# A change to a kernel

A Trainium2 kernel in raw Bass. Each change is traced through the code before it is run; then its result is given, and at the end why.

## The inputs

The reference program's inputs, by name, type and shape:

~~~text
L0_attn_a_x: float32 [32, 256, 128]
L0_attn_a_W_qkv: float32 [384, 128]
L0_attn_a_proj: float32 [16, 8, 128]
L0_attn_a_W_out: float32 [128, 128]
L0_attn_a_b_out: float32 [128]
L0_attn_b_wq: float32 [128, 128]
L0_attn_b_wk: float32 [128, 128]
L0_attn_b_wv: float32 [128, 256]
L0_attn_b_wg: float32 [128, 256]
L0_attn_b_wo: float32 [256, 128]
L0_ffn_wg_red: float32 [16, 128]
L0_ffn_wg: float32 [8, 16]
L0_ffn_w1: float32 [8, 128, 512]
L0_ffn_b1: float32 [8, 512]
L0_ffn_w2: float32 [8, 512, 128]
L0_ffn_b2: float32 [8, 128]
~~~

## The kernel

This version passes the check below. Parts that the changes do not touch are left out, as marked.

~~~python
from contextlib import ExitStack, contextmanager
import numpy as np
import concourse.bass as bass
from concourse import mybir
F32 = mybir.dt.float32
BF16 = mybir.dt.bfloat16
I32 = mybir.dt.int32
ALU = mybir.AluOpType
ACT = mybir.ActivationFunctionType
AX = mybir.AxisListType.X
ds = bass.ds
P = 128
NB = 32
TPB = 2
NT = NB * TPB
D = 128
EPS = 1e-5
H, HD, F = 16, 8, 128
KVW = HD + 1
CT = 32
U = 16
E, HID, GD = 8, 512, 16
HC = HID // P
HT = NT // 2
# ... lines 25 to 30 left out
RH, KD, VD = 8, 16, 256
# ... lines 32 to 56 left out
def known(b):
    return isinstance(b, int)
def build(nc, ap, out):
# ... lines 60 to 64 left out
    with ctx:
        bank = [ctx.enter_context(nc.psum_tensor(f"bank{i}", [P, 512], F32)) for i in range(8)]
# ... lines 67 to 70 left out
        buf = dict(
            bank=bank, xs=xs, xn_all=xn_all, ident=ident, next_stats=next_stats,
            xn=sb("xn", [P, TPB, D]), xnT=sb("xnT", [P, TPB * P]),
            stats=sb("stats", [P, TPB, 6]), both=sb("both", [P, TPB, 2]),
            diff=sb("diff", [P, TPB]), sq=sb("sq", [P, TPB]), mean=sb("mean", [P, TPB]), quarter=sb("quarter", [P, HT]),
            var=sb("var", [P, TPB]), rstd=sb("rstd", [P, TPB]), mhalf=sb("mhalf", [P, HT]),
# ... lines 77 to 89 left out
        with ExitStack() as c:
            shapes = dict(w4=[P, 4, D], wv=[P, VD], wgate=[P, VD], wo=[P, 2, D], tab=[P, 4, 256], tri=[P, P], quads=[P, 4],
                          octs=[P, RH])
            const = {n: c.enter_context(nc.sbuf_tensor(n, shape, F32)) for n, shape in shapes.items()}
# ... lines 94 to 102 left out
    bank = buf["bank"]
# ... lines 104 to 150 left out
            nc.tensor.matmul(bank[1][:, 0:E], wgr[:], wgT[:], start=True, stop=True).then_inc(pe_g, 1)
def stats_for_experts(nc, buf, b):
# ... lines 153 to 160 stand in the diff
        nc, buf = self.nc, self.buf
# ... lines 162 to 181 stand in the diff
        if not known(b) or b > 0:
# ... lines 183 to 195 stand in the diff
        last.then_inc(self.done, 1)
def load_bulk(sp, ap, buf, moe, bulk, part):
# ... lines 198 to 203 left out
    if part == 2:
        sp.dma_start(moe["U128"][:], ap["before"]).then_inc(bulk["w"], 16)
        sp.dma_start(moe["w2s"][:], ap["w2"]).then_inc(bulk["w"], 16)
        sp.dma_start(moe["b2bc"][:], ap["b2"].to_broadcast([P, E * D])).then_inc(bulk["w"], 16)
# ... lines 208 to 211 left out
def linear_attention(nc, ap, buf, moe, bulk, sem):
    bank, ident, xs = buf["bank"], buf["ident"], buf["xs"]
    RING, KV_BANK, AT_BANK, BT_BANK, MISC = bank[0:4], bank[4], bank[5], bank[6], bank[7]
    v_ps = AT_BANK[:, 0:TPB * D].rearrange("p (t h c) -> p t h c", t=TPB, h=H)
# ... lines 216 to 222 stand in the diff
        "xnT_ps", "xnT_sb", "qk_ps", "qk_sb", "rest", "mid", "lo"))
    stored, stacked = [S("stored0"), S("stored1")], [S("stacked0"), S("stacked1")]
    v_done, v_sb, feat, neg_act, neg_dve, expd, phi = (S(n) for n in (
        "v_ps", "v_sb", "feature", "neg_act", "neg_dve", "exp", "phi"))
    kv_done, kvT_sb, kvb_done, kv_sb, at_done, at_sb, bt_done, an_step, an_done = (S(n) for n in (
        "kv_ps", "kvT_sb", "kvb_ps", "kv_sb", "at_ps", "at_sb", "bt_ps", "an_step", "an"))
    anT_ps, anT_sb, y_done, biased, x_added = (S(n) for n in ("anT_ps", "anT_sb", "y_ps", "biased", "x_added"))
    bounce = nc.dram_tensor("a_bounce", (2, P, 3, 2, 256), BF16).ap()
    p_bounce = nc.dram_tensor("a_proj_bounce", (P, 3, F), BF16).ap()
    with ExitStack() as c:
# ... lines 233 to 237 left out
        qk, rest = sb("qk", [P, 2, 256]), sb("rest", [P, 2, 256])
        parts = sb("parts", [P, 3, 2, 256], BF16)
# ... lines 240 to 243 left out
        kphi, qphi = sb("kphi", [P, 8, 512]), sb("qphi", [P, 8, 512])
        kvS = sb("kvS", [P, H, CT])
        atS = sb("atS", [P, 2, 512])
        den, rec = sb("den", [P, TPB, H // 2]), sb("rec", [P, TPB, H // 2])
        an, anT = sb("an", [P, TPB, D]), sb("anT", [P, TPB * P])
# ... lines 249 to 257 left out
        def known(b):
            return isinstance(b, int)
        def holds(b, more):
            return not known(b) or b + more < NB
# ... lines 262 to 296 left out
        def _(pool):
            nc.gpsimd.memset(pstk[:], 0.0).then_inc(p_zero, 1)
# ... lines 299 to 307 stand in the diff
                pool.wait_ge(ln.done, b + 1)
                nc.gpsimd.tensor_tensor(xs[:, ds(2 * b, 2), :], xs[:, ds(2 * b, 2), :],
# ... lines 310 to 317 stand in the diff
            pool.wait_ge(ld, 64)
            ln.root(pool, 0)
            ln.scale_on_pool(pool, 0, xnT_ps)
# ... lines 321 to 327 stand in the diff
            def norm_transposes(b):
                pe.wait_ge(ln.done, b + 1)
                if not known(b) or b >= 1:
                    pe.wait_ge(qk_sb, 2 * b)
                if not known(b) or b >= 4:
                    pe.wait_ge(x_added, b - 3)
                for t in range(TPB):
                    last = nc.tensor.transpose(MISC[:, t * P:(t + 1) * P], buf["xn"][:, t, :], ident[:])
                last.then_inc(xnT_ps, 1)
# ... lines 337 to 348 left out
            def feature(b, p, s):
# ... lines 350 to 353 left out
                for j in range(2):
                    dst = RING[s % 4][:, j * 256:(j + 1) * 256]
# ... lines 356 to 375 left out
            def kv_transposes(b):
                pe.wait_ge(kvT_sb, b + 1)
                if not known(b) or b > 0:
                    pe.wait_ge(an_done, 2 * b)
# ... lines 380 to 396 stand in the diff
                if half:
                    pe.wait_ge(an_done, 2 * b + 1)
                for t in range(TPB):
                    for g in range(2):
                        last = nc.tensor.transpose(BT_BANK[:, (2 * t + g) * P:(2 * t + g + 1) * P],
                                                   atS[:, half, g * 256 + t * P:g * 256 + (t + 1) * P], ident[:])
                last.then_inc(bt_done, 1)
            def an_transposes(b):
                pe.wait_ge(an_done, 2 * b + 2)
                pe.wait_ge(qk_sb, 2 * (b + 4) if holds(b, 3) else 2 * NB)
# ... lines 407 to 409 left out
            def project(b):
                pe.wait_ge(anT_sb, b + 1)
                for t in range(TPB):
                    last = nc.tensor.matmul(y_ps[:, t, :], anT[:, t * P:(t + 1) * P], wout[:], start=True, stop=True)
                last.then_inc(y_done, 1)
            def body(b, p):
# ... lines 416 to 431 stand in the diff
                        back_transposes(b - 1, 1)
                    if s == 11 and before:
                        an_transposes(b - 1)
                    if s == 12 and holds(b, 2):
                        values(b + 2)
                    if s == 13:
# ... lines 438 to 445 stand in the diff
                norm_transposes(b)
                queries_keys(b, 0)
                queries_keys(b, 1)
                if b:
                    pe.wait_ge(v_sb, b)
                values(b)
# ... lines 452 to 462 stand in the diff
        @block.scalar
        def _(act):
            def copy_xnT(b):
# ... lines 466 to 468 left out
                nc.scalar.copy(buf["xnT"][:], MISC[:, 0:256]).then_inc(xnT_sb, 1)
            def copy_qk(b, p):
# ... lines 471 to 473 left out
                nc.scalar.copy(qk[:], MISC[:].rearrange("p (s n) -> p s n", s=2)).then_inc(qk_sb, 1)
            def high(b, p):
# ... lines 476 to 484 stand in the diff
                    act.wait_ge(kv_done, 4 * (b - 1))
                nc.scalar.copy(v32[:, p, :, :, 0:HD], v_ps).then_inc(v_sb, 1)
            def copy_kvT(b):
# ... lines 488 to 494 stand in the diff
                nc.scalar.copy(anT[:], MISC[:, 0:256]).then_inc(anT_sb, 1)
            def negative(b, s):
                act.wait_ge(feat, U * b + s + 1)
                nc.scalar.activation(neg[:, s % 4, :], RING[s % 4][:], ACT.Relu, scale=-1.0).then_inc(neg_act, 1)
            def exponential(b, s):
                if s % 2 == 0 or s == 9:
                    act.wait_ge(neg_act, (U // 2 + 1) * b + s // 2 + (2 if s >= 9 else 1))
                else:
                    act.wait_ge(neg_dve, (U // 2 - 1) * b + s // 2 + (0 if s > 9 else 1))
                nc.scalar.activation(ex[:, s % 4, :], neg[:, s % 4, :], ACT.Exp,
                                     scale=-1.0 if s % 2 == 0 or s == 9 else 1.0).then_inc(expd, 1)
            def body(b, p):
                before = not known(b) or b > 0
                for s in range(U):
# ... lines 509 to 514 left out
                    if s == 1 and holds(b, 2):
                        copy_xnT(b + 2)
                    if s == 3 and before:
                        copy_at(b - 1, 0)
                    if s == 4 and holds(b, 2):
                        copy_qk(b + 2, p)
                    if s == 5 and holds(b, 2):
# ... lines 522 to 529 stand in the diff
                        copy_kvT(b)
                    if s == 13 and holds(b, 2):
# ... lines 532 to 534 left out
            nc.scalar.copy(p_parts[:, 0], proj[:]).then_inc(p_split, 1)
            act.wait_ge(p_split, 2)
            nc.scalar.copy(p_parts[:, 1], p_rest[:]).then_inc(p_split, 1)
            for b in range(2):
# ... lines 539 to 545 stand in the diff
            exponential(b, U - 1)
# ... lines 547 to 550 left out
        def _(dve):
            def xn(t):
                return buf["xn"][:, t, :]
            def normalised(b):
                if not known(b) or b > 0:
                    dve.wait_ge(xnT_ps, b)
                ln.scale(dve, b, xn)
            def negative(b, s):
                dve.wait_ge(feat, U * b + s + 1)
                nc.vector.tensor_scalar_min(neg[:, s % 4, :], RING[s % 4][:], 0.0).then_inc(neg_dve, 1)
            def features(b, s):
                dve.wait_ge(expd, U * b + s + 1)
                if s < 8:
                    if not known(b) or b > 0:
                        dve.wait_ge(kv_done, 4 * b - 4 + s // 2 + 1)
                    dst = kphi[:, s, :]
# ... lines 567 to 591 stand in the diff
                nc.vector.tensor_tensor(xs[:, ds(2 * b, 2), :], y_ps, xs[:, ds(2 * b, 2), :],
                                        ALU.add).then_inc(x_added, 1)
            def body(b, p):
                before = not known(b) or b > 0
                for s in range(U):
# ... lines 597 to 600 left out
                    elif before:
                        features(b - 1, U - 2 + s)
                    if s == 6 and before:
                        normalise(b - 1, 0)
# ... lines 605 to 611 stand in the diff
                    if s == 13:
                        copy_kv(b)
                    if s == 15 and (not known(b) or b >= 2):
                        dve.wait_ge(x_added, b - 1)
# ... lines 616 to 621 stand in the diff
            dve.wait_ge(init, 1)
            dve.wait_ge(p_split, 1)
            nc.vector.tensor_tensor(p_rest[:], proj[:], p_parts[:, 0], ALU.subtract).then_inc(p_split, 1)
# ... lines 625 to 631 stand in the diff
            features(b, U - 2)
            features(b, U - 1)
            normalise(b, 0)
            normalise(b, 1)
            add(b)
            dve.wait_ge(x_added, NB)
            for b in (NB - 2, NB - 1):
# ... lines 639 to 646 left out
def expert_layer(nc, ap, buf, moe, sem, tag, const=None, out=None):
    back = NT if out is not None else HT
    bank, ident, xs, xn_all = buf["bank"], buf["ident"], buf["xs"], buf["xn_all"]
    S = lambda n: sem(f"{tag}_{n}")
    stat, power, normed = S("ln_stat"), S("ln_power"), S("normed")
    xnT_ps, xnT_sb, kept, lg_ps = S("xnT_ps"), S("xnT_sb"), S("kept"), S("logit_ps")
# ... lines 653 to 655 left out
    wl, xl, st = [S(f"ld_w{p}") for p in range(4)], [S(f"ld_x{p}") for p in range(4)], [S(f"st_y{p}") for p in range(4)]
    gat = [S(f"gather{i}") for i in range(8)]
    xT_ps, xT_sb, h_ps, h_sb, y_ps_done, y_sb = (S(n) for n in ("xT_ps", "xT_sb", "h_ps", "h_sb", "y_ps", "y_sb"))
    x_added, out_st, const_ld = S("x_added"), S("store_out"), S("ld_next")
    with ExitStack() as c:
        def sb(name, shape, dt=F32):
            return c.enter_context(nc.sbuf_tensor(f"{tag}_{name}", shape, dt))
        stats, both = buf["next_stats"], sb("both", [P, NT, 2])
        diff, sq, mean, var, rstd = (sb(n, [P, NT]) for n in ("diff", "sq", "mean", "var", "rstd"))
# ... lines 665 to 985 left out
def retention(nc, ap, buf, moe, const, sem):
    bank, ident, xs = buf["bank"], buf["ident"], buf["xs"]
    T_BANK, Q_BANK, VG_BANK = bank[0], bank[1], bank[2]
    S_BANK, D_BANK, O_BANK, OB_BANK = bank[3:5], bank[5], bank[6], bank[7]
    S = lambda n: sem(f"r_{n}")
    ln = Norm(nc, buf, sem, "r")
    fetched = [S(f"fetched{i}") for i in range(4)]
    xnT_ps, xnT_sb, a_ps, b_ps, v_ps, g_ps, v_sb, g_sb = (S(n) for n in (
        "xnT_ps", "xnT_sb", "a_ps", "b_ps", "v_ps", "g_ps", "v_sb", "g_sb"))
    turned, rotated, summed, prod_done, hi_done, rest_done, mid_done, lo_done = (S(n) for n in (
# ... lines 996 to 999 left out
    oT_sb, sq_sb, o_back, small_ps, small_step, ms_sb, root, gf_done, gated = (S(n) for n in (
        "oT_sb", "sq_sb", "o_back", "small_ps", "small_step", "ms_sb", "root", "gf", "gated"))
    gT_ps, gT_sb, y_ps, x_added = (S(n) for n in ("gT_ps", "gT_sb", "y_ps", "x_added"))
    bounce = nc.dram_tensor("r_bounce", (2, P, 3, 2, 256), BF16).ap()
    with ExitStack() as c:
        def sb(name, shape, dt=F32):
            return c.enter_context(nc.sbuf_tensor("r_" + name, shape, dt))
        w4, wv, wg, wo, tab, tri, quads, pairs = (const[n] for n in (
            "w4", "wv", "wgate", "wo", "tab", "tri", "quads", "octs"))
        xnT = sb("xnT", [P, 2, 256])
        r1, r2 = sb("r1", [P, 2, 256]), sb("r2", [P, 2, 256])
        qk, rest = sb("qk", [P, 2, 256]), sb("rest", [P, 2, 256])
        kcum, prod = sb("kcum", [P, 256]), sb("prod", [P, 2, 256])
        parts = sb("parts", [P, 3, 2, 256], BF16)
        stk = sb("stk", [NTERM * KD, 2, 2, RH, 256], BF16)
        v32, gate = sb("v32", [P, 2, TPB, RH, RHD]), sb("gate", [P, 2, TPB * RH, RHD])
        sT = sb("sT", [P, RH, SC])
        oTs, oSq = sb("oTs", [P, 512]), sb("oSq", [P, 512])
# ... lines 1018 to 1024 stand in the diff
            for b in range(FETCH_ROUNDS):
                body(b, b % 2)
            with eng.Fori(FETCH_ROUNDS // 2, NB // 2 - 2) as i:
                body(2 * i, 0)
                body(2 * i + 1, 1)
            for b in range(NB - 4, NB):
                body(b, b % 2)
        def known(b):
            return isinstance(b, int)
        def holds(b, more):
            return not known(b) or b + more < NB
        def after(b, n=0):
            return not known(b) or b > n
# ... lines 1038 to 1055 left out
        def _(pool):
            def rest_of(b):
                pool.wait_ge(hi_done, b + 1)
                nc.gpsimd.tensor_tensor(rest[:], qk[:], parts[:, 0], ALU.subtract).then_inc(rest_done, 1)
# ... lines 1060 to 1064 left out
            def low(b):
                pool.wait_ge(mid_done, b + 1)
                nc.gpsimd.tensor_tensor(parts[:, 2], rest[:], parts[:, 1], ALU.subtract).then_inc(lo_done, 1)
            def head_gates(b, p):
                pool.wait_ge(ms_sb, b + 1)
                nc.gpsimd.tensor_tensor(fac[:], ms[:], buf["mhalf"][:, 0:TPB * RH], ALU.pow).then_inc(root, 1)
                pool.wait_ge(root, b + 1)
                pool.wait_ge(g_sb, b + 1)
                if after(b):
                    pool.wait_ge(gated, b)
                nc.gpsimd.tensor_tensor(gf[:], gate[:, p], fac[:, :, None].to_broadcast([P, TPB * RH, RHD]),
                                        ALU.mult).then_inc(gf_done, 1)
            def fetch(first, count):
# ... lines 1078 to 1091 stand in the diff
            for b in range(2):
                ln.root(pool, b + 1)
                rest_of(b)
# ... lines 1095 to 1098 left out
            head_gates(NB - 1, 1)
        @block.tensor
        def _(pe):
            def norm_transposes(b, p):
# ... lines 1103 to 1111 stand in the diff
                    last = nc.tensor.transpose(T_BANK[:, t * P:(t + 1) * P], buf["xn"][:, t, :], ident[:])
                last.then_inc(xnT_ps, 1)
            def project(b, p, half):
                if half == 0:
                    pe.wait_ge(xnT_sb, b + 1)
                if half or after(b):
                    pe.wait_ge(turned, 2 * b + half)
                for side in range(2):
                    last = nc.tensor.matmul(Q_BANK[:, side * 256:(side + 1) * 256], w4[:, 2 * half + side, :],
# ... lines 1121 to 1130 stand in the diff
                last.then_inc(g_ps, 1)
# ... lines 1132 to 1138 stand in the diff
                last.then_inc(v_ps, 1)
            def scores(b, p, u):
                if u == 0:
                    pe.wait_ge(stacked[p], 16 * 2 * NTERM * ((b - p) // 2 + 1) if known(b) else 16 * NTERM * (b - p + 2))
                if after(b) or u >= 2:
# ... lines 1144 to 1157 left out
            def outputs(b, p, q):
                pe.wait_ge(off_sb, 4 * b + 2 * q + 2)
                pe.wait_ge(second_sb, 2 * b + q + 1)
                if q == 0:
                    pe.wait_ge(v_sb, b + 1)
                    if after(b):
                        pe.wait_ge(sq_sb, b)
                for r in range(4):
                    nc.tensor.matmul(O_BANK[RHD * r:RHD * (r + 1), q * 256:(q + 1) * 256], v32[:, p, 0, 4 * q + r, :],
                                     sT[:, 4 * q + r, 0:256], start=True, stop=False)
                for r in range(4):
                    last = nc.tensor.matmul(O_BANK[RHD * r:RHD * (r + 1), q * 256 + P:(q + 1) * 256], v32[:, p, 1, 4 * q + r, :],
                                            sT[:, 4 * q + r, 256:SC], start=False, stop=True)
                last.then_inc(o_ps, 1)
            def back_transposes(b):
                pe.wait_ge(oT_sb, b + 1)
                if after(b):
                    pe.wait_ge(gated, b)
                for t in range(TPB):
                    for q in range(2):
                        last = nc.tensor.transpose(OB_BANK[:, (2 * t + q) * P:(2 * t + q + 1) * P],
                                                   oTs[:, q * 256 + t * P:q * 256 + (t + 1) * P], ident[:])
# ... lines 1180 to 1195 stand in the diff
                pe.wait_ge(gated, b + 1)
                pe.wait_ge(xnT_sb, b + 4 if not known(b) or b + 4 <= NB else NB)
                for t in range(TPB):
                    for k in range(2):
                        last = nc.tensor.transpose(T_BANK[:, (2 * t + k) * P:(2 * t + k + 1) * P],
                                                   on[:, t, k * P:(k + 1) * P], ident[:])
# ... lines 1202 to 1208 stand in the diff
                                                wo[:, k, :], start=(k == 0), stop=(k == 1))
# ... lines 1210 to 1248 stand in the diff
            def copy_xnT(b, p):
                act.wait_ge(xnT_ps, b + 1)
                if not known(b) or b >= 2:
                    act.wait_ge(g_ps, b - 1)
                nc.scalar.copy(xnT[:, p, :], T_BANK[:, 0:256]).then_inc(xnT_sb, 1)
            def copy_v(b, p):
# ... lines 1255 to 1257 left out
                nc.scalar.copy(v32[:, p], VG_BANK[:].rearrange("p (t h c) -> p t h c", t=TPB, h=RH)).then_inc(v_sb, 1)
            def silu_g(b, p):
                act.wait_ge(g_ps, b + 1)
                if not known(b) or b >= 2:
                    act.wait_ge(gf_done, b - 1)
                nc.scalar.activation(gate[:, p], VG_BANK[:].rearrange("p (k c) -> p k c", c=RHD), ACT.Silu).then_inc(g_sb, 1)
            def high(b, p):
                act.wait_ge(rotated, b + 1)
                if after(b):
                    act.wait_ge(stored[1 - p], 8 * (b + p))
                nc.scalar.copy(parts[:, 0], qk[:]).then_inc(hi_done, 1)
            def middle(b):
                act.wait_ge(rest_done, b + 1)
                nc.scalar.copy(parts[:, 1], rest[:]).then_inc(mid_done, 1)
            def off_diagonal(b, u):
                act.wait_ge(first_sb, 4 * b + u + 1)
                nc.scalar.copy(sT[:, 2 * u:2 * u + 2, P:256],
                               S_BANK[u % 2][:].rearrange("p (h n) -> p h n", h=2)[:, :, P:256]).then_inc(off_sb, 1)
            def copy_oT(b):
                act.wait_ge(o_ps, 2 * b + 2)
                if after(b):
                    act.wait_ge(o_back, b)
                nc.scalar.copy(oTs[:], O_BANK[:]).then_inc(oT_sb, 1)
            def squares(b):
                if after(b):
                    act.wait_ge(small_ps, b + 1)
                nc.scalar.activation(oSq[:], O_BANK[:], ACT.Square).then_inc(sq_sb, 1)
            def copy_onT(b):
                act.wait_ge(gT_ps, b + 1)
                if after(b):
# ... lines 1288 to 1319 stand in the diff
            def xn(t):
                return buf["xn"][:, t, :]
            def normalised(b):
# ... lines 1323 to 1339 stand in the diff
            def first_diagonal(b, u):
                dve.wait_ge(s_ps, 4 * b + u + 1)
                if after(b):
                    dve.wait_ge(o_ps, 2 * b - 1 + u // 2)
                nc.vector.tensor_tensor(sT[:, 2 * u:2 * u + 2, 0:P],
                                        S_BANK[u % 2][:].rearrange("p (h n) -> p h n", h=2)[:, :, 0:P],
                                        tri[:, None, :].to_broadcast([P, 2, P]), ALU.mult).then_inc(first_sb, 1)
            def second_diagonal(b, q):
                dve.wait_ge(d_ps, 2 * b + q + 1)
                nc.vector.tensor_tensor(sT[:, 4 * q:4 * q + 4, 256:SC], D_BANK[:].rearrange("p (h n) -> p h n", h=4),
                                        tri[:, None, :].to_broadcast([P, 4, P]), ALU.mult).then_inc(second_sb, 1)
            def mean_square(b, p):
                dve.wait_ge(small_ps, b + 2)
                if after(b):
                    dve.wait_ge(root, b)
                nc.vector.tensor_tensor(ms[:], MS, d2[:, p, :], ALU.add).then_inc(ms_sb, 1)
            def denominators(b, p):
                dve.wait_ge(small_ps, b + 1)
                nc.vector.tensor_copy(dn[:], DEN).then_inc(small_step, 1)
                dve.wait_ge(small_step, 2 * b + 1)
                nc.vector.scalar_tensor_tensor(dn[:], dn[:], EPS, dn[:], ALU.mult, ALU.mult).then_inc(small_step, 1)
                dve.wait_ge(small_step, 2 * b + 2)
                nc.vector.tensor_scalar(d2[:, p, :], dn[:], EPS, None, ALU.max)
            def scale_heads(b):
                dve.wait_ge(o_back, b + 1)
                dve.wait_ge(gf_done, b + 1)
                if after(b):
                    dve.wait_ge(gT_ps, b)
                nc.vector.tensor_tensor(on[:].rearrange("p t c -> p (t c)"), OB_BANK[:],
                                        gf[:].rearrange("p k c -> p (k c)"), ALU.mult).then_inc(gated, 1)
            def add_fetched(k):
                dve.wait_ge(fetched[k], 128)
# ... lines 1372 to 1403 stand in the diff
                    add_fetched(3)
            ln.stats(dve, 0)
# ... lines 1406 to 1419 stand in the diff
    S = TPB * P
    angle = np.repeat(f(1.0) / f(10000.0) ** np.linspace(0.0, 1.0, KD // 2, dtype=f), 2).astype(f)
# ... lines 1422 to 1428 left out
    diff = idx[:, None] - idx[None, :]
# ... lines 1430 to 1433 left out
    tab = np.stack([c * row, c * scale * col, s * row, s * scale * col], 1).astype(f)
    quads = np.kron(np.eye(4), np.ones((RHD, 1))) / RHD
    octs = np.kron(np.eye(RH), np.ones((KD, 1)))
    return dict(
        tab=tab, tri=np.triu(np.ones((P, P), f)), quads=quads.astype(f), octs=octs.astype(f),
# ... lines 1439 to 1465 left out
~~~

## The check

Each version is built for the chip and then run in the instruction-level simulator with its race detector on. The run must end, and the outputs must be finite and agree with the reference within bounds. A version can fail by a data race, a semaphore race, a deadlock, NaN or inf, wrong values, a read of memory that it has not written, or a refusal by the build. The simulator fills memory that was never written with NaN and refuses most reads of bytes that still belong to an earlier tile.

## Change 1, to the kernel above

~~~diff
--- before.py
+++ after.py
@@ -153,8 +153,9 @@
     for t in range(TPB):
         nc.vector.bn_stats(buf["next_stats"][:, 2 * b + t, :], buf["xs"][:, 2 * b + t, :])
 class Norm:
-    def __init__(self, nc, buf, sem, tag):
-        self.nc, self.buf = nc, buf
+    def __init__(self, nc, buf, sem, tag, sums_on_pool=False):
+        self.nc, self.buf, self.sums_on_pool = nc, buf, sums_on_pool
+        self.stats_in, self.steps = (2, 8) if sums_on_pool else (4, 6)
         self.stat, self.power, self.done = sem(f"{tag}_ln_stat"), sem(f"{tag}_ln_power"), sem(f"{tag}_ln_done")
         self.centred = sem(f"{tag}_ln_centred")
     def stats(self, dve, b):
@@ -162,20 +163,29 @@
         for t in range(TPB):
             nc.vector.bn_stats(buf["stats"][:, t, :], buf["xs"][:, 2 * b + t, :]).then_inc(self.stat, 1)
         st = buf["stats"][:].rearrange("p t (o c) -> p t o c", o=2)
+        if self.sums_on_pool:
+            return
         dve.wait_ge(self.stat, 4 * b + 2)
         nc.vector.tensor_tensor(buf["both"][:], st[:, :, 0, 1:3], st[:, :, 1, 1:3], ALU.add).then_inc(self.stat, 1)
         nc.vector.tensor_tensor(buf["diff"][:], st[:, :, 0, 1], st[:, :, 1, 1], ALU.subtract).then_inc(self.stat, 1)
     def root(self, pool, b):
         nc, buf = self.nc, self.buf
-        pool.wait_ge(self.stat, 4 * b + 4)
+        pool.wait_ge(self.stat, self.stats_in * (b + 1))
+        n = self.steps * b
+        if self.sums_on_pool:
+            st = buf["stats"][:].rearrange("p t (o c) -> p t o c", o=2)
+            nc.gpsimd.tensor_tensor(buf["both"][:], st[:, :, 0, 1:3], st[:, :, 1, 1:3], ALU.add).then_inc(self.power, 1)
+            nc.gpsimd.tensor_tensor(buf["diff"][:], st[:, :, 0, 1], st[:, :, 1, 1], ALU.subtract).then_inc(self.power, 1)
+            n = n + 2
+            pool.wait_ge(self.power, n)
         nc.gpsimd.tensor_tensor(buf["sq"][:], buf["diff"][:], buf["diff"][:], ALU.mult).then_inc(self.power, 1)
         nc.gpsimd.tensor_scalar(buf["mean"][:], buf["both"][:, :, 0], 0.5, 0.0, ALU.mult, ALU.add).then_inc(self.power, 1)
         nc.gpsimd.tensor_scalar(buf["var"][:], buf["both"][:, :, 1], 1.0 / D, EPS, ALU.mult, ALU.add).then_inc(self.power, 1)
-        pool.wait_ge(self.power, 6 * b + 1)
+        pool.wait_ge(self.power, n + 1)
         nc.gpsimd.tensor_tensor(buf["sq"][:], buf["sq"][:], buf["quarter"][:, 0:TPB], ALU.mult).then_inc(self.power, 1)
-        pool.wait_ge(self.power, 6 * b + 4)
+        pool.wait_ge(self.power, n + 4)
         nc.gpsimd.tensor_tensor(buf["var"][:], buf["var"][:], buf["sq"][:], ALU.add).then_inc(self.power, 1)
-        pool.wait_ge(self.power, 6 * b + 5)
+        pool.wait_ge(self.power, n + 5)
         nc.gpsimd.tensor_tensor(buf["rstd"][:], buf["var"][:], buf["mhalf"][:, 0:TPB], ALU.pow).then_inc(self.power, 1)
     def scale_on_pool(self, pool, b, used):
         nc, buf = self.nc, self.buf
@@ -183,13 +193,13 @@
             pool.wait_ge(used, b)
         nc.gpsimd.tensor_tensor(buf["xn"][:], buf["xs"][:, ds(2 * b, 2), :],
                                 buf["mean"][:, :, None].to_broadcast([P, TPB, D]), ALU.subtract).then_inc(self.centred, 1)
-        pool.wait_ge(self.power, 6 * b + 6)
+        pool.wait_ge(self.power, self.steps * (b + 1))
         pool.wait_ge(self.centred, b + 1)
         nc.gpsimd.tensor_tensor(buf["xn"][:], buf["xn"][:],
                                 buf["rstd"][:, :, None].to_broadcast([P, TPB, D]), ALU.mult).then_inc(self.done, 1)
     def scale(self, dve, b, dst):
         nc, buf = self.nc, self.buf
-        dve.wait_ge(self.power, 6 * b + 6)
+        dve.wait_ge(self.power, self.steps * (b + 1))
         for t in range(TPB):
             last = nc.vector.tensor_scalar(dst(t), buf["xs"][:, 2 * b + t, :], buf["mean"][:, t:t + 1],
                                            buf["rstd"][:, t:t + 1], ALU.subtract, ALU.mult)
@@ -216,7 +226,7 @@
     back = BT_BANK[:].rearrange("p (t h c) -> p t h c", t=TPB, c=CT)
     y_ps = MISC[:, 0:TPB * D].rearrange("p (t c) -> p t c", t=TPB)
     S = lambda n: sem(f"a_{n}")
-    ln = Norm(nc, buf, sem, "a")
+    ln = Norm(nc, buf, sem, "a", sums_on_pool=True)
     ld, init, v_zero, p_split, p_stored, p_zero, p_stacked = (S(n) for n in (
         "ld", "init", "v_zero", "p_split", "p_stored", "p_zero", "p_stacked"))
     xnT_ps, xnT_sb, qk_ps, qk_sb, rest_done, mid_done, lo_done = (S(n) for n in (
@@ -299,9 +309,12 @@
             nc.gpsimd.memset(v32[:, :, :, :, HD:CT], 0.0).then_inc(v_zero, 1)
             pool.wait_ge(v_zero, 1)
             nc.gpsimd.memset(v32[:, :, :, :, HD:HD + 1], 1.0).then_inc(init, 1)
-            def split(b):
+            def rest_of(b):
                 pool.wait_ge(qk_sb, 2 * b + 2)
                 nc.gpsimd.tensor_tensor(rest[:], qk[:], parts[:, 0], ALU.subtract).then_inc(rest_done, 1)
+                pool.wait_ge(rest_done, b + 1)
+            def lower_parts(b):
+                nc.gpsimd.tensor_scalar(parts[:, 1], rest[:], 1.0, 0.0, ALU.mult, ALU.add).then_inc(mid_done, 1)
                 pool.wait_ge(mid_done, b + 1)
                 nc.gpsimd.tensor_tensor(parts[:, 2], rest[:], parts[:, 1], ALU.subtract).then_inc(lo_done, 1)
             def add_bias(b):
@@ -310,8 +323,10 @@
                                         bout[:, None, :].to_broadcast([P, TPB, D]), ALU.add).then_inc(biased, 1)
             def body(b, p):
                 if holds(b, 2):
-                    split(b + 2)
+                    rest_of(b + 2)
                 add_bias(b)
+                if holds(b, 2):
+                    lower_parts(b + 2)
                 if holds(b, 3):
                     ln.root(pool, b + 3)
                     ln.scale_on_pool(pool, b + 3, xnT_ps)
@@ -321,7 +336,8 @@
             for b in range(2):
                 ln.root(pool, b + 1)
                 ln.scale_on_pool(pool, b + 1, xnT_ps)
-                split(b)
+                rest_of(b)
+                lower_parts(b)
             rounds(pool, body)
         @block.tensor
         def _(pe):
@@ -380,17 +396,17 @@
                 for g in range(4):
                     last = nc.tensor.transpose(BT_BANK[:, g * P:(g + 1) * P], kvT[:, g * F:(g + 1) * F], ident[:])
                 last.then_inc(kvb_done, 1)
-            def attend(b, w):
-                pe.wait_ge(phi, U * b + 8 + w + 1)
-                if w == 0:
+            def attend(b, k):
+                pe.wait_ge(phi, U * b + 8 + 2 * k + 2)
+                if k == 0:
                     pe.wait_ge(kv_sb, b + 1)
                     pe.wait_ge(v_sb, b + 3 if holds(b, 2) else NB)
-                if w == 4:
+                if k == 2:
                     pe.wait_ge(at_sb, 2 * b + 1)
-                for j in range(2):
-                    r, g = 2 * (w % 2) + j, (w // 2) % 2
-                    last = nc.tensor.matmul(AT_BANK[CT * r:CT * (r + 1), g * 256:(g + 1) * 256], kvS[:, 2 * w + j, :],
-                                            qphi[:, w, j * 256:(j + 1) * 256], start=True, stop=True)
+                g = k % 2
+                for r in range(4):
+                    last = nc.tensor.matmul(AT_BANK[CT * r:CT * (r + 1), g * 256:(g + 1) * 256], kvS[:, 4 * k + r, :],
+                                            qphi[:, 2 * k + r // 2, r % 2 * 256:(r % 2 + 1) * 256], start=True, stop=True)
                 last.then_inc(at_done, 1)
             def back_transposes(b, half):
                 pe.wait_ge(at_sb, 2 * b + half + 1)
@@ -416,16 +432,16 @@
                 before = not known(b) or b > 0
                 for s in range(U):
                     feature(b, p, s)
-                    if s < 3 and before:
-                        attend(b - 1, s + 1)
+                    if s in (0, 2) and before:
+                        attend(b - 1, s // 2)
                     if s == 0 and holds(b, 2):
                         norm_transposes(b + 2)
                     if s in (2, 3) and holds(b, 2):
                         queries_keys(b + 2, s - 2)
                     if s == 5 and before:
                         back_transposes(b - 1, 0)
-                    if 4 <= s <= 7 and before:
-                        attend(b - 1, s)
+                    if s in (5, 7) and before:
+                        attend(b - 1, (s - 1) // 2)
                     if s in (5, 7, 9, 11):
                         key_value(b, p, (s - 5) // 2)
                     if s == 8 and before:
@@ -438,8 +454,6 @@
                         if before:
                             project(b - 1)
                         kv_transposes(b)
-                    if s == 15:
-                        attend(b, 0)
             pe.wait_ge(ld, 64)
             pe.wait_ge(init, 1)
             for b in range(2):
@@ -452,11 +466,11 @@
             pe.wait_ge(p_stacked, 16 * 2 * NTERM)
             rounds(pe, body)
             b = NB - 1
-            for w in range(1, 4):
-                attend(b, w)
+            for k in range(2):
+                attend(b, k)
             back_transposes(b, 0)
-            for w in range(4, 8):
-                attend(b, w)
+            for k in range(2, 4):
+                attend(b, k)
             back_transposes(b, 1)
             an_transposes(b)
             project(b)
@@ -476,9 +490,6 @@
                 if not known(b) or b > 0:
                     act.wait_ge(stored[1 - p], 8 * (b + p))
                 nc.scalar.copy(parts[:, 0], MISC[:].rearrange("p (s n) -> p s n", s=2)).then_inc(qk_sb, 1)
-            def middle(b):
-                act.wait_ge(rest_done, b + 1)
-                nc.scalar.copy(parts[:, 1], rest[:]).then_inc(mid_done, 1)
             def copy_v(b, p):
                 act.wait_ge(v_done, b + 1)
                 if not known(b) or b >= 2:
@@ -488,7 +499,7 @@
                 act.wait_ge(kv_done, 4 * b + 4)
                 nc.scalar.copy(kvT[:], KV_BANK[:]).then_inc(kvT_sb, 1)
             def copy_at(b, half):
-                act.wait_ge(at_done, 8 * b + 4 * half + 4)
+                act.wait_ge(at_done, 4 * b + 2 * half + 2)
                 nc.scalar.copy(atS[:, half, :], AT_BANK[:]).then_inc(at_sb, 1)
             def copy_anT(b):
                 act.wait_ge(anT_ps, b + 1)
@@ -522,8 +533,6 @@
                         high(b + 2, p)
                     if s == 7 and before:
                         copy_at(b - 1, 1)
-                    if s == 7 and holds(b, 2):
-                        middle(b + 2)
                     if s == 11 and before:
                         copy_anT(b - 1)
                     if s == 12:
@@ -539,7 +548,6 @@
                 copy_xnT(b)
                 copy_qk(b, b)
                 high(b, b)
-                middle(b)
                 copy_v(b, b)
             rounds(act, body)
             b = NB - 1
@@ -567,25 +575,26 @@
                 else:
                     w = s - 8
                     if not known(b) or b > 0:
-                        dve.wait_ge(at_done, 8 * b + w - 7)
+                        dve.wait_ge(at_done, 4 * b - 3 + w // 2)
                     dst = qphi[:, w, :]
                 nc.vector.scalar_tensor_tensor(dst, RING[s % 4][:], 0.0, ex[:, s % 4, :], ALU.max,
                                                ALU.add).then_inc(phi, 1)
             def copy_kv(b):
                 dve.wait_ge(kvb_done, b + 1)
-                nc.vector.tensor_copy(kvS[:], BT_BANK[:].rearrange("p (h c) -> p h c", c=CT)).then_inc(kv_sb, 1)
+                if known(b) and b == 0:
+                    dve.wait_ge(an_step, 1)
+                nc.vector.tensor_copy(kvS[:, :, 0:KVW],
+                                      BT_BANK[:].rearrange("p (h c) -> p h c", c=CT)[:, :, 0:KVW]).then_inc(kv_sb, 1)
             def normalise(b, half):
                 n = 2 * b + half
                 dve.wait_ge(bt_done, n + 1)
                 nc.vector.tensor_scalar(den[:], back[:, :, :, HD], 1e-8, None, ALU.add).then_inc(an_step, 1)
-                dve.wait_ge(an_step, 2 * n + 1)
+                dve.wait_ge(an_step, 2 * n + 2)
                 nc.vector.reciprocal(rec[:], den[:]).then_inc(an_step, 1)
-                dve.wait_ge(an_step, 2 * n + 2)
-                for t in range(TPB):
-                    dst = an[:, t, half * (D // 2):(half + 1) * (D // 2)].rearrange("p (h c) -> p h c", c=HD)
-                    last = nc.vector.tensor_tensor(dst, back[:, t, :, 0:HD],
-                                                   rec[:, t, :, None].to_broadcast([P, H // 2, HD]), ALU.mult)
-                last.then_inc(an_done, 1)
+                dve.wait_ge(an_step, 2 * n + 3)
+                dst = an[:, :, half * (D // 2):(half + 1) * (D // 2)].rearrange("p t (h c) -> p t h c", c=HD)
+                nc.vector.tensor_tensor(dst, back[:, :, :, 0:HD], rec[:, :, :, None].to_broadcast([P, TPB, H // 2, HD]),
+                                        ALU.mult).then_inc(an_done, 1)
             def add(b):
                 dve.wait_ge(y_done, b + 1)
                 dve.wait_ge(biased, b + 1)
@@ -605,7 +614,7 @@
                     if s == 7 and known(b) and b == 1:
                         dve.wait_ge(bulk["x"], 16 * (NT // 8 - 1))
                     if s == 7 and holds(b, 3):
-                        dve.wait_ge(ln.power, 6 * b + 18)
+                        dve.wait_ge(ln.power, 8 * b + 18)
                         ln.stats(dve, b + 3)
                     if s == 9 and before:
                         normalise(b - 1, 1)
@@ -616,6 +625,7 @@
                         stats_for_experts(nc, buf, b - 2)
                     if s == 13 and before:
                         add(b - 1)
+            nc.vector.memset(kvS[:], 0.0).then_inc(an_step, 1)
             dve.wait_ge(bulk["x0"], 16)
             ln.stats(dve, 0)
             dve.wait_ge(ld, 64)
@@ -625,7 +635,7 @@
             dve.wait_ge(p_split, 3)
             nc.vector.tensor_tensor(p_parts[:, 2], p_rest[:], p_parts[:, 1], ALU.subtract).then_inc(p_split, 1)
             for b in (1, 2):
-                dve.wait_ge(ln.power, 6 * b)
+                dve.wait_ge(ln.power, 8 * b - 6)
                 ln.stats(dve, b)
             rounds(dve, body)
             b = NB - 1
@@ -1018,7 +1028,7 @@
         dn, d2, ms = sb("dn", [P, TPB * RH]), sb("d2", [P, 2, TPB * RH]), sb("ms", [P, TPB * RH])
         fac, gf = sb("fac", [P, TPB * RH]), sb("gf", [P, TPB * RH, RHD])
         on, onT = sb("on", [P, TPB, VD]), sb("onT", [P, 4 * P])
-        MS, DEN = T_BANK[:, 256:256 + TPB * RH], T_BANK[:, 272:272 + TPB * RH]
+        MS, DEN = VG_BANK[:, 256:256 + TPB * RH], VG_BANK[:, 272:272 + TPB * RH]
         block = c.enter_context(nc.Block())
         FETCH_ROUNDS = 6
         def rounds(eng, body):
@@ -1078,14 +1088,14 @@
                 for i in range(first, first + count):
                     fetch_rows(pool, buf, moe, HT + i, fetched[i // 8])
             def body(b, p):
+                if holds(b, 3):
+                    ln.root(pool, b + 3)
                 if after(b):
                     head_gates(b - 1, 1 - p)
                 if holds(b, 2):
                     rest_of(b + 2)
                     weigh(b + 2, p)
                     low(b + 2)
-                if holds(b, 3):
-                    ln.root(pool, b + 3)
                 if known(b) and b < FETCH_ROUNDS:
                     fetch(8 + 4 * b, 4)
             ln.root(pool, 0)
@@ -1103,9 +1113,6 @@
                 pe.wait_ge(ln.done, b + 1)
                 if not known(b) or b >= 4:
                     pe.wait_ge(gT_sb, b - 3)
-                if not known(b) or b >= 2:
-                    pe.wait_ge(ms_sb, b - 2)
-                    pe.wait_ge(small_step, 2 * (b - 2) + 1)
                 if after(b):
                     pe.wait_ge(xnT_sb, b)
                 for t in range(TPB):
@@ -1121,10 +1128,7 @@
                                             xnT[:, p, :], start=True, stop=True)
                 last.then_inc((a_ps, b_ps)[half], 1)
             def gates(b, p):
-                pe.wait_ge(xnT_sb, b + 1)
                 pe.wait_ge(v_sb, b + 1)
-                if not known(b) or b >= 2:
-                    pe.wait_ge(x_added, b - 1)
                 for t in range(TPB):
                     last = nc.tensor.matmul(VG_BANK[:, t * VD:(t + 1) * VD], xnT[:, p, t * P:(t + 1) * P], wg[:],
                                             start=True, stop=True)
@@ -1132,7 +1136,11 @@
             def values(b, p):
                 pe.wait_ge(xnT_sb, b + 1)
                 if after(b):
-                    pe.wait_ge(g_sb, b)
+                    pe.wait_ge(small_step, 2 * b - 1)
+                if after(b, 1):
+                    pe.wait_ge(ms_sb, b - 1)
+                if after(b, 2):
+                    pe.wait_ge(x_added, b - 2)
                 for t in range(TPB):
                     last = nc.tensor.matmul(VG_BANK[:, t * VD:(t + 1) * VD], xnT[:, p, t * P:(t + 1) * P], wv[:],
                                             start=True, stop=True)
@@ -1180,16 +1188,16 @@
                 last.then_inc(o_back, 1)
             def mean_squares(b):
                 pe.wait_ge(sq_sb, b + 1)
-                if after(b):
-                    pe.wait_ge(gT_sb, b)
+                pe.wait_ge(g_sb, b + 2 if not known(b) or b + 2 <= NB else NB)
                 for t in range(TPB):
                     for q in range(2):
-                        nc.tensor.matmul(T_BANK[:, 256 + 8 * t + 4 * q:260 + 8 * t + 4 * q],
+                        nc.tensor.matmul(VG_BANK[:, 256 + 8 * t + 4 * q:260 + 8 * t + 4 * q],
                                          oSq[:, q * 256 + t * P:q * 256 + (t + 1) * P], quads[:], start=True, stop=True)
             def sums(b, p):
                 pe.wait_ge(prod_done, b + 1)
+                pe.wait_ge(g_sb, b + 1)
                 for t in range(TPB):
-                    last = nc.tensor.matmul(T_BANK[:, 272 + 8 * t:280 + 8 * t], prod[:, p, t * P:(t + 1) * P], pairs[:],
+                    last = nc.tensor.matmul(VG_BANK[:, 272 + 8 * t:280 + 8 * t], prod[:, p, t * P:(t + 1) * P], pairs[:],
                                             start=True, stop=True)
                 last.then_inc(small_ps, 1)
             def gated_transposes(b):
@@ -1202,7 +1210,7 @@
                 last.then_inc(gT_ps, 1)
             def output_product(b):
                 pe.wait_ge(gT_sb, b + 1)
-                pe.wait_ge(v_sb, b + 3 if not known(b) or b + 3 <= NB else NB)
+                pe.wait_ge(g_sb, b + 3 if not known(b) or b + 3 <= NB else NB)
                 for t in range(TPB):
                     for k in range(2):
                         last = nc.tensor.matmul(VG_BANK[:, t * D:(t + 1) * D], onT[:, (2 * t + k) * P:(2 * t + k + 1) * P],
@@ -1210,39 +1218,45 @@
                 last.then_inc(y_ps, 1)
             def body(b, p):
                 scores(b, p, 0)
-                scores(b, p, 1)
-                if after(b):
-                    back_transposes(b - 1)
+                if holds(b, 2):
+                    norm_transposes(b + 2, p)
+                if after(b, 1):
+                    output_product(b - 2)
+                if after(b):
                     mean_squares(b - 1)
                 sums(b, p)
-                gates(b, p)
-                scores(b, p, 2)
-                scores(b, p, 3)
-                if holds(b, 2):
-                    norm_transposes(b + 2, p)
-                outputs(b, p, 0)
+                scores(b, p, 1)
                 if holds(b, 2):
                     project(b + 2, p, 0)
+                if after(b):
+                    back_transposes(b - 1)
+                scores(b, p, 2)
+                if holds(b, 2):
+                    project(b + 2, p, 1)
+                outputs(b, p, 0)
+                scores(b, p, 3)
                 if holds(b, 1):
                     values(b + 1, 1 - p)
+                if after(b):
+                    gated_transposes(b - 1)
                 outputs(b, p, 1)
-                if holds(b, 2):
-                    project(b + 2, p, 1)
-                if after(b):
-                    gated_transposes(b - 1)
-                    output_product(b - 1)
+                if holds(b, 1):
+                    gates(b + 1, 1 - p)
             for b in range(2):
                 norm_transposes(b, b)
                 project(b, b, 0)
                 project(b, b, 1)
             values(0, 0)
+            gates(0, 0)
             rounds(pe, body)
             b = NB - 1
+            output_product(b - 1)
+            mean_squares(b)
+            nc.tensor.matmul(VG_BANK[:, 288:296], oSq[:, 0:P], pairs[:], start=True, stop=True).then_inc(small_ps, 1)
             back_transposes(b)
-            mean_squares(b)
-            nc.tensor.matmul(T_BANK[:, 288:296], oSq[:, 0:P], pairs[:], start=True, stop=True).then_inc(small_ps, 1)
             gated_transposes(b)
             pe.wait_ge(x_added, NB - 1)
+            pe.wait_ge(ms_sb, NB)
             output_product(b)
         @block.scalar
         def _(act):
@@ -1288,32 +1302,31 @@
                     act.wait_ge(y_ps, b)
                 nc.scalar.copy(onT[:], T_BANK[:]).then_inc(gT_sb, 1)
             def body(b, p):
-                if after(b):
-                    copy_oT(b - 1)
-                    squares(b - 1)
                 off_diagonal(b, 0)
-                off_diagonal(b, 1)
-                silu_g(b, p)
-                off_diagonal(b, 2)
-                off_diagonal(b, 3)
                 if holds(b, 2):
                     copy_xnT(b + 2, p)
+                off_diagonal(b, 1)
+                off_diagonal(b, 2)
+                if holds(b, 2):
+                    high(b + 2, p)
                 if holds(b, 1):
                     copy_v(b + 1, 1 - p)
-                if holds(b, 2):
-                    high(b + 2, p)
+                off_diagonal(b, 3)
                 if after(b):
                     copy_onT(b - 1)
                 if holds(b, 2):
                     middle(b + 2)
+                copy_oT(b)
+                if holds(b, 1):
+                    silu_g(b + 1, 1 - p)
+                squares(b)
             for b in range(2):
                 copy_xnT(b, b)
                 high(b, b)
                 middle(b)
             copy_v(0, 0)
+            silu_g(0, 0)
             rounds(act, body)
-            copy_oT(NB - 1)
-            squares(NB - 1)
             copy_onT(NB - 1)
         @block.vector
         def _(dve):
@@ -1323,17 +1336,16 @@
                 if after(b):
                     dve.wait_ge(xnT_ps, b)
                 ln.scale(dve, b, xn)
+            def turn(b, half):
+                dve.wait_ge((a_ps, b_ps)[half], b + 1)
+                nc.vector.tensor_tensor((r1, r2)[half][:], Q_BANK[:].rearrange("p (s n) -> p s n", s=2),
+                                        tab[:, 2 * half:2 * half + 2, :], ALU.mult).then_inc(turned, 1)
             def rotate(b):
-                dve.wait_ge(a_ps, b + 1)
-                nc.vector.tensor_tensor(r1[:], Q_BANK[:].rearrange("p (s n) -> p s n", s=2), tab[:, 0:2, :],
-                                        ALU.mult).then_inc(turned, 1)
-                dve.wait_ge(b_ps, b + 1)
-                nc.vector.tensor_tensor(r2[:], Q_BANK[:].rearrange("p (s n) -> p s n", s=2), tab[:, 2:4, :],
-                                        ALU.mult).then_inc(turned, 1)
                 dve.wait_ge(turned, 2 * b + 2)
                 if after(b):
                     dve.wait_ge(lo_done, b)
                 nc.vector.tensor_tensor(qk[:], r1[:], r2[:], ALU.add).then_inc(rotated, 1)
+            def running_sum(b):
                 dve.wait_ge(rotated, b + 1)
                 nc.vector.tensor_tensor_scan(kcum[:], moe["ones"][:, 0:1].to_broadcast([P, 256]), qk[:, 1, :], 0.0,
                                              ALU.mult, ALU.add).then_inc(summed, 1)
@@ -1372,32 +1384,40 @@
                 for i in range(8):
                     add_rows(nc, buf, moe, HT + 8 * k + i)
             def add(b):
-                dve.wait_ge(y_ps, b + 1)
+                if holds(b, 1):
+                    dve.wait_ge(small_ps, b + 3)
+                else:
+                    dve.wait_ge(y_ps, b + 1)
                 nc.vector.tensor_tensor(xs[:, ds(2 * b, 2), :], VG_BANK[:, 0:256].rearrange("p (t c) -> p t c", t=TPB),
                                         xs[:, ds(2 * b, 2), :], ALU.add).then_inc(x_added, 1)
             def body(b, p):
                 first_diagonal(b, 0)
+                if holds(b, 3):
+                    ln.stats(dve, b + 3)
+                if after(b, 2):
+                    dve.wait_ge(x_added, b - 2)
+                    stats_for_experts(nc, buf, b - 3)
+                if after(b, 1):
+                    add(b - 2)
+                if after(b):
+                    mean_square(b - 1, 1 - p)
+                denominators(b, p)
                 first_diagonal(b, 1)
                 second_diagonal(b, 0)
-                if after(b):
-                    mean_square(b - 1, 1 - p)
-                denominators(b, p)
-                if after(b, 1):
-                    add(b - 2)
                 if holds(b, 2):
-                    normalised(b + 2)
+                    turn(b + 2, 0)
                 first_diagonal(b, 2)
+                if holds(b, 2):
+                    turn(b + 2, 1)
+                    rotate(b + 2)
+                if after(b):
+                    scale_heads(b - 1)
                 first_diagonal(b, 3)
                 second_diagonal(b, 1)
                 if holds(b, 2):
-                    rotate(b + 2)
-                if after(b):
-                    scale_heads(b - 1)
+                    running_sum(b + 2)
                 if holds(b, 3):
-                    ln.stats(dve, b + 3)
-                if after(b, 1):
-                    dve.wait_ge(x_added, b - 1)
-                    stats_for_experts(nc, buf, b - 2)
+                    normalised(b + 3)
                 if known(b) and b < FETCH_ROUNDS and b % 2:
                     add_fetched(b // 2)
                 if known(b) and b == FETCH_ROUNDS - 1:
@@ -1406,14 +1426,18 @@
             for b in range(2):
                 normalised(b)
                 ln.stats(dve, b + 1)
+                turn(b, 0)
+                turn(b, 1)
                 rotate(b)
+                running_sum(b)
+            normalised(2)
             rounds(dve, body)
+            add(NB - 2)
             mean_square(NB - 1, 1)
-            add(NB - 2)
             scale_heads(NB - 1)
             add(NB - 1)
             dve.wait_ge(x_added, NB)
-            for b in (NB - 2, NB - 1):
+            for b in range(NB - 3, NB):
                 stats_for_experts(nc, buf, b)
 def tables():
     f = np.float32
~~~

### Trace

1. Diff, in order.
- `Norm`: flag `sums_on_pool`; `stats_in, steps` are (2, 8) or (4, 6). `both` and `diff` may move to Pool; `power` counts change.
- Attention Pool: `split` becomes `rest_of` and `lower_parts`; `parts[:, 1]` moves from ACT to Pool.
- Attention PE: `attend` takes four heads, 4 `at_done` per block instead of 8, at s 0, 2, 5, 7.
- Attention ACT: `middle` removed, `copy_at` count changed.
- Attention DVE: `at_done` count, `copy_kv` copies 9 of 32 columns, `kvS` memset, `an_step` shifted by 1, one multiply per `normalise`, `power` waits 8b+18 and 8b-6.
- Retention: MS and DEN move from `T_BANK` to `VG_BANK`; PE, ACT, DVE and Pool bodies reordered; `rotate` split; normalisation one block earlier, add and expert statistics later.

2. `Norm` on Pool. For b=0, `both` and `diff` bring `power` to 2, and `pool.wait_ge(self.power, n)` waits 2. `sq`, `mean`, `var` bring 5, scaled `sq` 6, `var` 7, `rstd` 8. The waits are n+1=3, n+4=6, n+5=7, and the end is 8(b+1)=8. For b=3, n=26 and the end is 32. `stat` gets 2 per block, matching `stats_in`.

Can DVE overwrite `stats` early? `stats(b+3)` waits 8b+18 = 8(b+2)+2, the two sums of root(b+2). In the prologue 8b-6 is 2 and 10. Both close it. `both` is rewritten only after the n+4 wait, which covers its readers `mean` and `var`. With the flag off, 4(b+1) and steps 6 give the old numbers.

3. `parts`. Pool waits `qk_sb` 2b+2, writes `rest`, waits `rest_done`, writes `parts[:, 1]`, waits `mid_done`, writes `parts[:, 2]`. ACT's `high` waited on `stored[1 - p]` before its increment of `qk_sb`, so the earlier stores have left `parts` before Pool writes it. All operands are SBUF, legal for Pool.

4. Waits removed with `middle`: ACT no longer waits `rest_done` b+1. Did that guard `qk`, which `copy_qk(b+1)` overwrites? In the loop, `copy_qk(b+3)` follows norm_transposes(b+3), which waits `ln.done` b+4; Pool produces that after `rest_of(b+2)` in its order and after its `rest_done` wait. That closes the loop. In the prologue Pool does scale(1) before `rest_of(0)`, so this chain does not cover `copy_qk(1)`. The three lines before the copy in `copy_qk` are left out. Printed `high` has only the `stored` wait, later. No printed line shows a missing guard; the only reader of `qk` on printed lines is Pool's `rest_of`, but the decision lies in unseen lines and remains a risk.

5. `attend`. Head 4k+r equals old 2w+j with w=2k+r//2, j=r%2; quadrant r and g=k%2 also match. It waits `phi` 16b+10+2k, covering w=2k+1. `copy_at` waits 4b+2 and 4b+4, after k=1 and k=3. `features` waits 4b-3+w//2: for b=1, w=7 this is 4, attend(0,3). Correct.

Is there a cycle? In body b, attend(b-1,1) is at s=2, `copy_at(b-1, 0)` at s=3, back transposes and k=2 at s=5 with `at_sb` 2(b-1)+1, k=3 at s=7 and `copy_at(b-1, 1)` at s=7. The last `phi`, feature 15 of b-1, comes early in DVE body b. No cycle. k=0 stands after body b's values(b+2) and waits `v_sb` b+3, so `AT_BANK` is free of ACT's read. The tail runs k=0..3.

6. `kvS`. Memset raises `an_step` to 1; `copy_kv(0)` waits 1; normalise n gives 2n+2 and 2n+3, as waited. Columns 9:32 are read as zero. PE waits `kv_sb`, which follows the memset. `kvS` rewriting follows kv_transposes(b), after attend(b-1,3) on PE.

The single multiply has patterns of three free dims [2, 8, 8]. The Trainium skill (DVE: scalar operands, raw-bit mode, write accounting and state across instructions) gives this tensor-tensor layout three 3-D patterns, with partitions carried apart, so it fits. It has one PSUM input, `back`.

7. `VG_BANK` in body b: output_product(b-2) columns 0:256 after `g_sb` b+1, mean_squares(b-1) 256:272, sums(b) 272:288, then `small_ps` b+1. DVE add(b-2) waits `small_ps` b+1, `mean_square(b-1)` b+1, `denominators(b)` b+1, so no DVE read overlaps PE writes. values(b+1) waits `small_step` 2b+1, `ms_sb` b, `x_added` b-1: exactly those reads. At b=0 only the first applies; at b=1 the first two. gates(b+1) waits `v_sb` b+2; the next small products wait `g_sb` b+2.

Does a start flag harm other columns? The Trainium skill (PSUM — Partial Sum Buffer) says it clears bits, not data; each accumulation pair finishes before the next group starts.

8. Tail: could output_product(30) write over reads by add(29)? It waits `gT_sb` 31, hence gated_transposes(30), hence `gated` 31, scale_heads(30), which follows those reads on DVE. The dummy matmul gives `small_ps` 33, wanted by add(30) and mean_square(31). The last product waits `x_added` 31 and `ms_sb` 32; add(31) waits `y_ps` 32.

9. `T_BANK`: norm_transposes(b+2) waits `gT_sb` b-1, copy_onT(b-2) in the previous ACT body, and `xnT_sb` b+2. gated_transposes(b-1) waits `xnT_sb` b+3. No DVE reader is left, so the dropped `ms_sb` and `small_step` waits are unneeded there.

10. Normalisation: prologue normalised(2) waits `power` 18 and `xnT_ps` 2. In body b, `stats(b+3)` precedes normalised(b+3), and Pool's root(b+3) is first in its body, so it cannot sit behind `weigh`. The last is b=28, block 31. `mean` is rewritten only after `stat` from stats(b+3), after normalised(b+2) on DVE.

11. Cycles in retention: DVE turn(b+2,0) needs project half 0, after scores 1; project half 1 needs that turn; scores 2 needs off_diagonal(b,0). `high` needs rotate(b+2), which needs both halves and `lo_done` b+2. Head gates(b-1) need sums(b), which needs `g_sb` b+1 from the previous ACT body. `silu_g(b+1)` follows gates(b+1), after outputs(b,1). All run forward.

12. Reuse: `kcum` is guarded by `rotate`'s `lo_done` wait, after `weigh`. `oSq` waits `small_ps` b+1; `O_BANK` waits `sq_sb` b; `gate` waits `gf_done`. Expert statistics cover 0..28 in bodies and 29..31 at the end, after `x_added` NB.

13. Weighing: no printed line breaks. The riskiest new access is DVE and PE sharing `VG_BANK`, closed by the three waits in `values` and by `small_ps`. The uncertain place is `copy_qk(1)` in the prologue, whose guard is unseen; a fault there would be a data race. The forecast is that it passes.

Verdict before the run: it passes the check (chance of passing: 77 in 100).

### Result

The version passed the check.

## Why change 1 passed

A near version failed with a data race:

~~~text
PsumBankConflict: PSUM bank conflict (core 0): DVE READ(bank2) and the earlier PE WRITE(bank2) both use PSUM bank 2, partitions 0-31, and nothing orders them: the earlier instruction is PE instruction #4232 and engine DVE is only synchronized with PE instructions through #4226.
Prior Instruction I-7677 :  PE Matmult out=[dt.float32@bank2_set+280:[[512, 128], [1, 8]]] in=[dt.float32@octs_set:[[8, 128], [1, 8]], dt.float32@r_prod_set+128:[[512, 128], [1, 128]]] start_tensor_calc=True stop_tensor_calc=True tile_size=(128, 128) tile_position=(0, 0)  update:S[r_small_ps]++1
[cut]
~~~

From that version to this one:

~~~diff
--- before.py
+++ after.py
@@ -1385,5 +1385,8 @@
                     add_rows(nc, buf, moe, HT + 8 * k + i)
             def add(b):
-                dve.wait_ge(y_ps, b + 1)
+                if holds(b, 1):
+                    dve.wait_ge(small_ps, b + 3)
+                else:
+                    dve.wait_ge(y_ps, b + 1)
                 nc.vector.tensor_tensor(xs[:, ds(2 * b, 2), :], VG_BANK[:, 0:256].rearrange("p (t c) -> p t c", t=TPB),
                                         xs[:, ds(2 * b, 2), :], ALU.add).then_inc(x_added, 1)
@@ -1392,4 +1395,7 @@
                 if holds(b, 3):
                     ln.stats(dve, b + 3)
+                if after(b, 2):
+                    dve.wait_ge(x_added, b - 2)
+                    stats_for_experts(nc, buf, b - 3)
                 if after(b, 1):
                     add(b - 2)
@@ -1413,7 +1419,4 @@
                 if holds(b, 3):
                     normalised(b + 3)
-                if after(b, 1):
-                    dve.wait_ge(x_added, b - 1)
-                    stats_for_experts(nc, buf, b - 2)
                 if known(b) and b < FETCH_ROUNDS and b % 2:
                     add_fetched(b // 2)
@@ -1435,5 +1438,5 @@
             add(NB - 1)
             dve.wait_ge(x_added, NB)
-            for b in (NB - 2, NB - 1):
+            for b in range(NB - 3, NB):
                 stats_for_experts(nc, buf, b)
 def tables():
~~~

The place most easily broken is bank 2, `VG_BANK`. MS and DEN now share it with the output product that `add` reads. In PE body b, `output_product(b - 2)` is followed by `mean_squares(b - 1)` and `sums(b, p)` in that bank.

The line that keeps it right is `dve.wait_ge(small_ps, b + 3)` in `add(b)`. For `add(b - 2)` it waits for b+1, which the last matmul of `sums(b, p)` raises. For block 30 it waits for 33, raised by the extra matmul after 32 sums. Block 31 has no later small product and keeps the `y_ps` wait.

The near version waited only for `y_ps`. Its message names a PE write at `bank2_set+280` that updates `r_small_ps`: the second matmul of `sums`. The synchronised point #4226 is six instructions before #4232, which fits four mean-square matmuls and two sums after the last output product. The DVE reader is not named, but of the three DVE reads of bank 2 only `add` did not wait for `small_ps`, and its `y_ps` wait reaches only the last output product.

The deciding rule is from the message: two engines on one bank and the same partitions need an order. The Trainium skill (PSUM — Partial Sum Buffer) agrees, and says that disjoint columns do not help. In the other direction, `values` waits for `small_step`, `ms_sb` and `x_added` before PE writes again.

The trace in hindsight. The forecast was right. Step 7 decided it: `add(b - 2)`, `mean_square(b - 1)` and `denominators(b)` all wait for `small_ps` b+1, and `values(b + 1)` waits for 2b+1, b and b-1. Recounted, these hold. The tail of step 8 holds too: 33, 31 and 32.

Two smaller statements are wrong. Step 1 says that `add` moves later: `add(b - 2)` stays in body b and comes earlier there, while `output_product` moves one block later. Step 4 says that its chain closes the loop: Pool scales block 2 before `rest_of(1)`, so the chain leaves `copy_qk(2)` in body 0 uncovered as well as `copy_qk(1)`.

Step 4 rested on left-out lines of `copy_qk`; the pass settles that doubt for the checker, without showing which line guards `qk`. The order of `scores` in step 11 also leans on partly unseen waits. On a chip: not run.

To carry over. When small matmul outputs move into a PSUM bank that another engine reads, check that each reader waits for the last matmul in that bank before its read, not merely for the one whose columns it takes, and that the next writer waits for every reader.
